# A change to a kernel

A Trainium2 kernel in raw Bass. Each change is traced through the code before it is run; then its result is given, and at the end why.

## The inputs

The reference program's inputs, by name, type and shape:

~~~text
L0_attn_x: float32 [4, 512, 128]
L0_attn_wq: float32 [1024, 128]
L0_attn_bq: float32 [1024]
L0_attn_wk: float32 [1024, 128]
L0_attn_bk: float32 [1024]
L0_attn_wv: float32 [1024, 128]
L0_attn_bv: float32 [1024]
L0_attn_wo: float32 [128, 1024]
L0_attn_bo: float32 [128]
L0_ffn_keys: float32 [16, 128]
L0_ffn_w1: float32 [16, 512, 128]
L0_ffn_b1: float32 [16, 512]
L0_ffn_w2: float32 [16, 128, 512]
L0_ffn_b2: float32 [16, 128]
L0_ffn_rw: float32 [16, 128]
L0_ffn_rb: float32 [16]
L0_c: float32 [4, 128]
L0_wmod: float32 [128, 768]
~~~

## The kernel

This version passes the check below. Parts that the changes do not touch are left out, as marked.

~~~python
import concourse.bass as bass
from concourse import mybir
from contextlib import ExitStack
B, S, E = 4, 512, 128
H, DH = 16, 64
HP = H * DH // 128
TOK = B * S
QT = S // 128
NX, F, TOPK = 16, 512, 4
FT = F // 128
UNITS = HP * B
STEPS = UNITS * QT
WS = 16.0
SCORE_SCALE = DH ** -0.5
EPS = 1e-5
NEG = -1.0e30
LAG = 3
ROUND = float(2 ** 23)
GROUPS = B // 2
ROWS = 2 * S * TOPK
TILES = ROWS // 128 + NX - 1
PT_BLOCKS = 3 * (QT - 1) + QT
# ... lines 23 to 30 stand in the diff
        return ("n", u - 2) if u >= 2 else None
    if i == 2:
        return ("k", u + 2) if u + 2 < UNITS else None
    if hp == 1:
        return ("wo", b - 1, 1) if b else ("bvwo",)
    if hp == 5:
        return ("wo", b, 0)
    if b + 1 < B:
        return {0: None, 2: ("v", b + 1, 0), 3: ("v", b + 1, 1), 4: ("v", b + 1, 2),
                6: ("v", b + 1, 3), 7: ("v", b + 1, 4)}[hp]
# ... lines 41 to 46 stand in the diff
        return ("ln1", b + 1)
    if i == 0 and b and hp in (4, 5):
        return ({4: "ln2", 5: "logit"}[hp], b - 1)
    if i == 1 and b and hp == 6:
        return ("count", b - 1)
    if i == 0 and b == 0 and hp == 4:
        return ("logc",)
    return None
LN_ORDER = [(1, 0), (1, 1), (1, 2), (2, 0), (1, 3), (2, 1), (2, 2), (2, 3)]
LN_AT = {key: n + 1 for n, key in enumerate(LN_ORDER)}
# ... lines 57 to 61 left out
def middle_counts():
# ... lines 63 to 69 left out
    for n, job in enumerate(order):
# ... lines 71 to 73 left out
def adaln_block(nc, x, c_t, wmod, w_qkv, b_qk, bv_t, wo_t, bo_rows, keys_t, rw_t, rb_row, w12, b1_t, b2,
                cos_sin, future, identity, tri, numbers, spare, out):
# ... lines 76 to 80 left out
    JOBS, JOB_AT, JOB_DONE = middle_counts()
    with ExitStack() as ctx:
        def sb(name, shape, dt=f32):
            return ctx.enter_context(nc.sbuf_tensor(name, shape, dt))
        def sem(name):
            return ctx.enter_context(nc.semaphore(name))
# ... lines 87 to 92 left out
        w_hi = sb("w_hi", [128, 3, 1024], f16)
        w_lo = sb("w_lo", [128, 3, 1024], f16)
        wo_sb = sb("wo_sb", [128, HP * E])
        vo = [sb(f"vo{n}", [128, HP, QT, 128]) for n in range(2)]
# ... lines 97 to 100 left out
        def early(cols, dt=f32):
            words = cols if dt == f16 else 2 * cols
            at[0] -= words
            part = fw_flat[:, at[0]:at[0] + words]
            return part if dt == f16 else part.bitcast(dt)
        w_raw = early(3 * 1024)
        future_raw = early(128)
        bv_wide = early(HP * 128).rearrange("p (g e) -> p g e", g=HP)
        wm = early(6 * 128).rearrange("p (m e) -> p m e", m=6)
        silu_b = early(B * 128).rearrange("p (b e) -> p b e", b=B)
        zero = early(2 * E, f16)
# ... lines 112 to 121 stand in the diff
        rope = sb("rope", [128, 2, S])
        bqk = sb("bqk", [128, 2, HP])
        bv_col = sb("bv_col", [128, HP])
        bo_b = sb("bo_b", [128, E])
        c_col = sb("c_col", [128, B])
        c_tmp = sb("c_tmp", [128, B])
        silu_c = sb("silu_c", [128, B])
        mod_t = sb("mod_t", [128, 2, B])
# ... lines 130 to 155 left out
        ones = sb("ones", [128, 128])
        minus = sb("minus", [128, NX])
# ... lines 158 to 160 left out
        ones_h = sb("ones_h", [128, 128], f16)
# ... lines 162 to 180 left out
        part_h = sb("part_h", [2, 128], f16)
# ... lines 182 to 185 left out
        def late(cols, dt=f32):
            words = cols if dt == f32 else cols // 2
            part = vo[0][:, :, :, :].rearrange("p g i d -> p (g i d)")[:, end[0]:end[0] + words]
# ... lines 189 to 198 left out
        y_all = vo[1][:, :, :, :].rearrange("p g i d -> p (g i d)")
# ... lines 200 to 204 left out
        bank = [ctx.enter_context(nc.psum_tensor(f"bank{n}", [128, 512], f32)) for n in range(4)]
        pair = [ctx.enter_context(nc.psum_tensor(f"pair{n}", [128, 2, 512], f32)) for n in range(2)]
        bank += [pair[n // 2][:, n % 2, :] for n in range(4)]
        ld_c, ld_wm, ld_k, ld_b, ld_bv = sem("ld_c"), sem("ld_wm"), sem("ld_k"), sem("ld_b"), sem("ld_bv")
        ld_wv, ld_wqk, ld_wo = sem("ld_wv"), sem("ld_wqk"), sem("ld_wo")
        ld_x = [sem(f"ld_x{b}") for b in range(B)]
        consts, zeroed, cleared, bias_scaled, masks_here = (sem(n) for n in (
            "consts", "zeroed", "cleared", "bias_scaled", "masks_here"))
        silu_e, silu_v, mod_mm, mod_ev, wide_mm, wide_ev = (sem(n) for n in (
            "silu_e", "silu_v", "mod_mm", "mod_ev", "wide_mm", "wide_ev"))
# ... lines 215 to 221 stand in the diff
        score_mm, maxed, exp_done, pt_mm, pt_a, pt_b, pv_mm, o_inv, o_ev = (sem(n) for n in (
            "score_mm", "maxed", "exp_done", "pt_mm", "pt_a", "pt_b", "pv_mm", "o_inv", "o_ev"))
        fw_ld, fw_hi, fw_lo, fw2_ld = sem("fw_ld"), sem("fw_hi"), sem("fw_lo"), sem("fw2_ld")
        half_sum, gated, added = sem("half_sum"), sem("gated"), sem("added")
        tok_norm, tok_scaled, tok_ready, row_hi, row_lo = sem("tok_norm"), sem("tok_scaled"), sem("tok_ready"), sem("row_hi"), sem("row_lo")
        keys_done, shifted, top_exp, w4_ready, taken_ready, slots_ready, owner_ready = (sem(n) for n in (
            "keys_done", "shifted", "top_exp", "w4_ready", "taken_ready", "slots_ready", "owner_ready"))
        b2_hi_done, b2_split, b2_out, b2_here = sem("b2_hi_done"), sem("b2_split"), sem("b2_out"), sem("b2_here")
        scattered = [sem(f"scattered{g}") for g in range(GROUPS)]
        ld_xt = [sem(f"ld_xt{n}") for n in range(XT)]
        up_mm, gelu_done, down_mm, y_ev = (sem(n) for n in (
            "up_mm", "gelu_done", "down_mm", "y_ev"))
        expert_here, meta_here = sem("expert_here"), sem("meta_here")
        ld_meta = [sem(f"ld_meta{n}") for n in range(XT)]
# ... lines 236 to 241 stand in the diff
            return hb[:, b, S:2 * S]
        def rows_of(b):
# ... lines 244 to 250 stand in the diff
            engine.wait_ge(masks_here, 2)
        block = ctx.enter_context(nc.Block())
        @block.sync
        def _(sp):
# ... lines 255 to 269 stand in the diff
            for b in range(1, B):
                load_x(b)
            sp.dma_start(k_t[:, :], keys_t).then_inc(ld_k, 16)
            sp.dma_start(rw_sb[:, :], rw_t).then_inc(ld_k, 16)
            sp.dma_start(rb_sb[:, :], rb_row).then_inc(ld_k, 16)
            sp.dma_start(tri_sb[:, :], tri).then_inc(ld_k, 16)
            sp.dma_start(num[:, :], numbers).then_inc(ld_k, 16)
            sp.dma_start(b1_sb[:, :, :], b1_t).then_inc(ld_k, 16)
# ... lines 278 to 299 left out
            def load_tile(J):
                g, j = divmod(J, TILES)
# ... lines 302 to 323 left out
            for J in range(GROUPS * TILES):
                load_tile(J)
                if J == ADD_UP - 2:
                    sp.wait_ge(mid_free, JOB_DONE[("wo", B - 1, 1)])
# ... lines 328 to 337 left out
        def _(pe):
            mm = nc.tensor.matmul
            def three(dst, a_hi, a_lo, b_hi, b_lo):
                mm(dst, a_hi, b_hi, start=True, stop=False)
                mm(dst, a_hi, b_lo, start=False, stop=False)
                return mm(dst, a_lo, b_hi, start=False, stop=True)
            def take_bank(job):
                n = JOB_AT[job] - 1
                if n:
                    pe.wait_ge(mid_free, JOB_DONE[JOBS[n - 1]])
                else:
                    pe.wait_ge(mod_ev, 1)
            pe.wait_ge(ld_wm, 32)
            pe.wait_ge(silu_v, 1)
            for n in range(2):
                last = mm(bank[0][:, n * B:(n + 1) * B], wm[:, n, :], silu_c[:, :], start=True, stop=True)
            last.then_inc(mod_mm, 1)
            pe.wait_ge(ln_xn, 1)
# ... lines 356 to 373 stand in the diff
                t, part = divmod(k, 2)
# ... lines 375 to 396 stand in the diff
                    project(job[1], "qk".index(kind))
                    return
                take_bank(job)
                if kind == "n":
                    pe.wait_ge(o_inv, job[1] + 1)
                    for i in range(QT):
                        for a in range(2):
                            last = mm(bank[0][a * 64:a * 64 + 64, i * 128:(i + 1) * 128],
                                      row_inv[:, 2 * i + a:2 * i + a + 1].broadcast_to([128, DH]),
                                      ident[:, :], start=True, stop=True)
                elif kind == "ln1":
                    pe.wait_ge(ln_xn, job[1] + 1)
                    for t in range(QT):
                        last = nc.tensor.transpose(bank[0][:, t * 128:(t + 1) * 128], tok_f32[:, t, :], ident[:, :])
# ... lines 411 to 416 stand in the diff
                    pe.wait_ge(ld_wo, 16)
                    for hp in range(HP):
                        last = mm(bank[0][:, 0:E], bv_wide[:, hp, :], wo_sb[:, hp * E:(hp + 1) * E],
                                  start=hp == 0, stop=hp == HP - 1)
                elif kind == "logc":
                    pe.wait_ge(keys_done, 2)
                    mm(bank[0][:, 0:NX], ones[:, :], k_neg[:, :], start=True, stop=False)
                    last = mm(bank[0][:, 0:NX], ones[0:1, :], rb_sb[0:1, :], start=False, stop=True)
                elif kind == "wo":
# ... lines 426 to 428 left out
                    for i in range(QT):
                        toks = slice(i * 128, (i + 1) * 128)
                        for hp in heads:
                            last = mm(bank[0][:, toks], ot[:, hp % 4, toks], wo_sb[:, hp * E:(hp + 1) * E],
                                      start=i == 0 and hp % 4 == 0, stop=hp % 4 == 3, skip_group_check=True)
                elif kind == "ln2":
                    pe.wait_ge(tok_ready, job[1] + 1)
                    for t in range(QT):
                        last = nc.tensor.transpose(bank[0][:, t * 128:(t + 1) * 128], tok_f32[:, t, :], ident[:, :])
                elif kind == "logit":
                    pe.wait_ge(mid_free, JOB_DONE[("ln2", job[1])])
                    for t in range(QT):
                        toks = slice(t * 128, (t + 1) * 128)
                        mm(bank[0][:, t * NX:(t + 1) * NX], h_f32[:, toks], k_w[:, :], start=True, stop=False)
                        last = mm(bank[0][:, t * NX:(t + 1) * NX], mid[:, toks], minus[:, :], start=False, stop=True)
                elif kind == "count":
# ... lines 445 to 448 left out
                    last = mm(every, tri_sb[:, :], part, start=True, stop=False, skip_group_check=True)
                    for t in range(1, QT):
                        last = mm(every[:, t:QT, :], ones_h[:, :], part[:, 0:QT - t, :], start=False, stop=False, skip_group_check=True)
                    if second:
                        for t in range(QT):
                            mm(every, ones_h[:, :], taken[:, 0, t:t + 1, :].broadcast_to([128, QT, NX]),
                               start=False, stop=False, skip_group_check=True)
                        for n in range(2 * QT):
                            last = mm(bank[0][:, QT * NX:(QT + 1) * NX], ones_h[:, :], taken[:, n // QT, n % QT, :],
                                      start=False, stop=n == 2 * QT - 1, skip_group_check=True)
                last.then_inc(mid_ready, 1)
            def scores(u, i):
                g = u * QT + i
                if i == 0:
                    pe.wait_ge(rot_sum, u * 2 + 2)
# ... lines 464 to 472 stand in the diff
                    mm(pair[i % 2][:, a, 0:n], qk[rows, u % 2, 0, i * 128:(i + 1) * 128], qk[rows, u % 2, 1, 0:n],
                       start=True, stop=False, skip_group_check=True)
                for a in range(2):
                    last = mm(pair[i % 2][:, a, n - 128:n], ident_b[:, :], future_b[:, :], start=False, stop=True, skip_group_check=True)
                last.then_inc(score_mm, 1)
            def transposes(g):
                i = g % QT
                for a in range(2):
                    pe.wait_ge(exp_done, g * 2 + a + 1)
                    if g:
                        pe.wait_ge((pt_a, pt_b)[a], g)
                    for j in range(i + 1):
                        last = nc.tensor.transpose(bank[2 + a][:, j * 128:(j + 1) * 128],
                                                   p_sb[i][a][:, j * 128:(j + 1) * 128], ident[:, :])
                    last.then_inc(pt_mm, 1)
            def values(u):
                b, hp = divmod(u, HP)
                pe.wait_ge(pt_a, (u + 1) * QT)
# ... lines 491 to 500 stand in the diff
                                  pt_sb[a][:, 4 * j:3 * j + QT, :], start=j == 0, stop=j == QT - 1, skip_group_check=True)
                last.then_inc(pv_mm, 1)
            for g in range(STEPS + QT):
                u, i = divmod(g, QT)
                if u < UNITS:
                    scores(u, i)
                    if slot_a(u, i):
                        job_on_pe(slot_a(u, i))
# ... lines 509 to 516 left out
            def up(J):
# ... lines 518 to 523 left out
                for f in range(FT):
                    cols = slice(f * 128, (f + 1) * 128)
                    last = three(bank[4 + J % 3][:, cols], w1_now[J % 2][:, 0, cols], w1_now[J % 2][:, 1, cols],
                                 xt[J % XT][:, 0, :], xt[J % XT][:, 1, :])
                last.then_inc(up_mm, 1)
            def down(J):
# ... lines 530 to 534 left out
                dst = bank[2 + J % 2][:, 0:E]
                mm(dst, part_h[:, :], b2_now[J % 4][:, :], start=True, stop=False)
                for f in range(FT):
                    cols = slice(f * 128, (f + 1) * 128)
                    last = mm(dst, g_f32[J % GR][:, cols], w2_now[J % 4][:, cols], start=False, stop=f == FT - 1)
                last.then_inc(down_mm, 1)
            for J in range(GROUPS * TILES + FLAG):
                if J < GROUPS * TILES:
                    up(J)
                if J in TAIL:
                    job_on_pe(TAIL[J])
                if J >= FLAG:
                    down(J - FLAG)
        @block.scalar
        def _(act):
# ... lines 550 to 558 stand in the diff
                else:
                    act.wait_ge(ln_f32, 1)
                A(h_hi(b), h_f32, ACT.Copy).then_inc(ln_hi, 1)
            def unscale(u, m):
                n = 2 * u + m
                if n >= 2:
                    act.wait_ge(rot_sum, n - 1)
                elif n == 0:
                    act.wait_ge(bias_scaled, 1)
                act.wait_ge(mid_ready, JOB_AT[("qk"[m], u)])
                A(raw[m][:, :], bank[0][:, :], ACT.Identity, bias=bqk[:, m, u % HP:u % HP + 1],
                  scale=(-SCORE_SCALE / WS, 1.0 / WS)[m]).then_inc(mid_free, 1)
# ... lines 571 to 599 stand in the diff
                if u:
                    act.wait_ge(pt_mm, 2 * ((u - 1) * QT + i + 1))
                for a in range(2):
                    k = 2 * i + a
                    A(p_sb[i][a][:, 0:n], pair[i % 2][:, a, 0:n], ACT.Exp, bias=row_max[u % 2][:, k:k + 1], scale=-1.0,
                      accum_out=row_sum[u % 2][:, k:k + 1]).then_inc(exp_done, 1)
            def evacuate(g):
                i = g % QT
                act.wait_ge(pt_mm, g * 2 + 1)
                A(pt_sb[0][:, i:4 * i + 1:3, :], bank[2][:, 0:(i + 1) * 128].rearrange("p (j k) -> p j k", k=128), ACT.Copy).then_inc(pt_a, 1)
            def job_on_act(job):
                kind = job[0]
                if kind in ("q", "k"):
                    unscale(job[1], "qk".index(kind))
                elif kind == "n":
                    act.wait_ge(mid_ready, JOB_AT[job])
                    A(ot[:, job[1] % 4, :], bank[0][:, :], ACT.Copy).then_inc(mid_free, 1)
                elif kind == "v":
                    act.wait_ge(mid_ready, JOB_AT[job])
                    dst, src = v_out(job[1], job[2], bank[0][:, :])
                    A(dst, src, ACT.Copy, scale=1.0 / WS).then_inc(mid_free, 1)
                elif kind == "ln2":
                    act.wait_ge(mid_ready, JOB_AT[job])
                    act.wait_ge(ln_lo, min(B, job[1] + 3))
                    A(h_f32, bank[0][:, :], ACT.Copy).then_inc(mid_free, 1)
                    A(mid[:, :], bank[0][:, :], ACT.Square).then_inc(mid_free, 1)
            def row_round(b):
                act.wait_ge(tok_ready, b + 1)
                A(rows_of(b)[:, :, 0:E], tok_f32, ACT.Copy).then_inc(row_hi, 1)
            def top_exps(b):
                act.wait_ge(shifted, b + 1)
                A(w4[:, b, :, :], w4[:, b, :, :], ACT.Exp).then_inc(top_exp, 1)
            def expert_high(e):
# ... lines 633 to 635 left out
                A(fw[:, e, 0, :], stage[:, :], ACT.Copy, scale=WS).then_inc(fw_hi, 1)
            for g in range(STEPS + QT):
                u, i = divmod(g, QT)
                b, hp = divmod(u, HP)
# ... lines 640 to 654 left out
                if b == 0 and hp == 6 and i == 0:
                    act.wait_ge(ld_k, 16 * 7)
                    A(b2_hl[:, 0, :], b2_raw[:, :], ACT.Copy, scale=WS).then_inc(b2_hi_done, 1)
# ... lines 658 to 663 left out
            def gelu(J):
# ... lines 665 to 669 left out
                for f in range(FT):
                    cols = slice(f * 128, (f + 1) * 128)
                    A(g_f32[J % GR][:, cols], bank[4 + J % 3][:, cols], ACT.Gelu, bias=b1_now[J % 3][:, f:f + 1],
                      scale=1.0 / WS).then_inc(gelu_done, 1)
# ... lines 674 to 682 left out
        def _(dve):
# ... lines 684 to 692 left out
            v.memset(ones[:, :], 1.0).then_inc(consts, 1)
            v.memset(half[:, :], -0.5).then_inc(consts, 1)
# ... lines 695 to 699 left out
            step(v.tensor_tensor(silu_c[:, :], c_col[:, :], c_tmp[:, :], ALU.mult))
            v.tensor_copy(silu_b, silu_c[:, :].unsqueeze(2).broadcast_to([128, B, 128])).then_inc(silu_v, 1)
# ... lines 702 to 706 left out
                    v.bn_aggr(mv[:, t, :], stats[:, t, :]).then_inc(dve_own, 1)
                settle(QT)
                v.tensor_scalar_add(var_e[:, :], mv[:, :, 1], EPS).then_inc(ln_var, 1)
            def normalise(ln, b):
                dve.wait_ge(ln_rstd, LN_AT[(ln, b)])
                for t in range(QT):
                    last = v.tensor_scalar(tok_f32[:, t, :], x_tok[:, b * QT + t, :], mv[:, t, 0:1], rstd[:, t:t + 1],
                                           ALU.subtract, ALU.mult)
# ... lines 715 to 724 stand in the diff
            dve.wait_ge(mod_mm, 1)
# ... lines 726 to 737 stand in the diff
                if n >= 2:
                    dve.wait_ge(rot_sum, n - 1)
                dve.wait_ge(mid_free, JOB_DONE[("qk"[m], u)])
                v.memset(waited[:, m:m + 1], 0.0)
                v.stream_shuffle(rot_s[m][:, :], raw[m][:, :], neighbours).then_inc(swapped, 1)
# ... lines 743 to 772 stand in the diff
                                axis=AX.X, op=ALU.min).then_inc(maxed, 1)
            def evacuate(g):
                i = g % QT
                dve.wait_ge(pt_mm, g * 2 + 2)
                v.tensor_copy(pt_sb[1][:, i:4 * i + 1:3, :], bank[3][:, 0:(i + 1) * 128].rearrange("p (j k) -> p j k", k=128)).then_inc(pt_b, 1)
            def invert(u):
                dve.wait_ge(exp_done, u * 8 + 8)
                if u:
                    dve.wait_ge(mid_ready, JOB_AT[("n", u - 1)])
                v.reciprocal(row_inv[:, :], row_sum[u % 2][:, :]).then_inc(o_inv, 1)
            def keep_size(n, part):
                gate, sign = (gate_a, gate_b)[n][:, :, :], mid[:, :].rearrange("p (b e) -> p b e", b=B)
                if part == 0:
                    step(v.tensor_scalar(sign, gate, 0.0, 2.0, ALU.is_ge, ALU.mult))
                elif part == 1:
                    step(v.scalar_tensor_tensor(gate, gate, -1.0, gate, ALU.mult, ALU.max))
                elif part == 2:
                    step(v.tensor_scalar_max(gate, gate, 0.25))
                else:
                    v.scalar_tensor_tensor(gate, sign, -1.0, gate, ALU.add, ALU.mult).then_inc(gates_kept, 1)
            def job_on_dve(job):
                kind = job[0]
                if kind == "n":
                    dve.wait_ge(mid_free, JOB_DONE[job])
                    dve.wait_ge(pv_mm, job[1] + 1)
                    v.tensor_tensor(ot[:, job[1] % 4, :], bank[1][:, :], ot[:, job[1] % 4, :], ALU.mult).then_inc(o_ev, 1)
                elif kind == "ln1":
                    dve.wait_ge(mid_ready, JOB_AT[job])
                    v.tensor_scalar(h_f32, bank[0][:, :], mod_t[:, 1, job[1]:job[1] + 1], mod_t[:, 0, job[1]:job[1] + 1],
                                    ALU.mult, ALU.add).then_inc(mid_free, 1)
                elif kind == "bvwo":
                    dve.wait_ge(mid_ready, JOB_AT[job])
                    v.tensor_tensor(bo_b[:, :], bank[0][:, 0:E], bo_b[:, :], ALU.add).then_inc(mid_free, 1)
                elif kind == "logc":
                    dve.wait_ge(mid_ready, JOB_AT[job])
                    v.tensor_copy(logit_c[:, :], bank[0][:, 0:NX]).then_inc(mid_free, 1)
                elif kind == "wo":
                    b, part = job[1:]
                    dve.wait_ge(mid_ready, JOB_AT[job])
                    src = bank[0][:, :].rearrange("p (i e) -> p i e", i=QT)
                    dst = mid[:, :].rearrange("p (i e) -> p i e", i=QT)
                    if part == 0:
                        if b:
                            dve.wait_ge(added, b)
                        v.tensor_tensor(dst, src, bo_b[:, :].unsqueeze(1).broadcast_to([128, QT, E]), ALU.add).then_inc(mid_free, 1)
                    else:
                        dve.wait_ge(mid_free, JOB_DONE[("wo", b, 0)])
                        v.tensor_tensor(dst, src, dst, ALU.add).then_inc(mid_free, 1)
            def take_logits(b):
                dve.wait_ge(mid_ready, JOB_AT[("logit", b)])
                v.tensor_tensor(logit[:, :, :], bank[0][:, 0:QT * NX].rearrange("p (t x) -> p t x", t=QT),
                                logit_c[:, :].unsqueeze(1).broadcast_to([128, QT, NX]), ALU.add).then_inc(mid_free, 1)
            def choose(b, part):
                each = [128, QT, TOPK, NX]
                if part == 0:
                    dve.wait_ge(mid_free, JOB_DONE[("logit", b)])
# ... lines 829 to 831 left out
                    v.tensor_tensor(w4[:, b, :, :], top[:, :, 0:TOPK], top[:, :, 0:1].broadcast_to([128, QT, TOPK]),
                                    ALU.subtract).then_inc(shifted, 1)
# ... lines 834 to 845 left out
            def weights_of(b, part):
# ... lines 847 to 850 left out
                if part == 0:
# ... lines 852 to 854 left out
                    step(v.tensor_tensor(w4[:, b, :, :], w4[:, b, :, :], w4_sum[:, :].unsqueeze(2).broadcast_to([128, QT, TOPK]),
                                         ALU.mult))
                elif part == 1:
                    dve.wait_ge(row_lo, b + 1)
                    step(v.tensor_tensor(spread[:, :, :, :], hot, w4[:, b, :, :].unsqueeze(3).broadcast_to(each), ALU.mult))
                    step(v.tensor_reduce(rows_of(b)[:, :, 2 * E + 2 * NX:ROW].bitcast(f32),
                                         spread[:, :, :, :].rearrange("p t k x -> p t x k"), axis=AX.X, op=ALU.add))
                else:
                    step(v.tensor_tensor(spread[:, :, :, :], hot, own_row.unsqueeze(3).broadcast_to(each), ALU.mult))
                    step(v.tensor_reduce(back_row[:, :, :], spread[:, :, :, :].rearrange("p t k x -> p t x k"), axis=AX.X, op=ALU.add))
                    v.tensor_copy(rows_of(b)[:, :, 2 * E:2 * E + 2 * NX].bitcast(u32), back_row[:, :, :]).then_inc(w4_ready, 1)
            def ranks(b):
# ... lines 867 to 869 left out
                v.tensor_copy(rank[:, b % 2, :, :], bank[0][:, 0:QT * NX].rearrange("p (t x) -> p t x", t=QT)).then_inc(mid_free, 1)
                dve.wait_ge(mid_free, JOB_DONE[("count", b)])
            def place(g, part):
                grid = tmp[0:1, :, :].rearrange("p a s -> p (a s)")[:, 0:TILES * NX].rearrange("p (j x) -> p j x", j=TILES)
                shape = [1, TILES, NX]
                if part == 0:
                    step(v.tensor_scalar(blocks[:, :], count[:, :], 1.0 / 128, 63.5 / 128, ALU.mult, ALU.add))
                    step(v.tensor_scalar_add(blocks[:, :], blocks[:, :], ROUND))
                    step(v.tensor_scalar_add(blocks[:, :], blocks[:, :], -ROUND))
                elif part == 1:
                    step(v.tensor_tensor_scan(upto[:, :], ones[:, 0:NX], blocks[:, :], 0.0, ALU.mult, ALU.add))
                    step(v.tensor_tensor(first_row[:, :], upto[:, :], blocks[:, :], ALU.subtract))
                    step(v.tensor_scalar(first_row[:, :], first_row[:, :], 128.0, None, ALU.mult))
# ... lines 883 to 889 left out
            def place_rows(g, n, part):
                each = [128, QT, TOPK, NX]
                if part == 0:
                    step(v.tensor_tensor(rank[:, n, :, :], rank[:, n, :, :],
                                         first_row[:, :].unsqueeze(1).broadcast_to([128, QT, NX]), ALU.add))
                    step(v.tensor_tensor(onehot[:, n, :, :, :], onehot[:, n, :, :, :],
                                         rank[:, n, :, :].unsqueeze(2).broadcast_to(each), ALU.mult))
                else:
                    step(v.tensor_reduce(slot_f[:, :, :], onehot[:, n, :, :, :], axis=AX.X, op=ALU.add))
                    v.tensor_copy(slot[:, 2 * g + n, :, :], slot_f[:, :, :]).then_inc(slots_ready, 1)
            def prepare(hp, i):
                if hp == 0 and i == 3:
                    dve.wait_ge(ld_bv, 32)
                    v.tensor_copy(bv_wide, bv_col[:, :].unsqueeze(2).broadcast_to([128, HP, 128])).then_inc(bv_here, 1)
                if hp == 1 and i == 0:
# ... lines 905 to 912 stand in the diff
                    keep_size(1, i)
                if hp == 7 and i == 0:
                    dve.wait_ge(b2_hi_done, 1)
                    v.scalar_tensor_tensor(b2_hl[:, 1, :], b2_raw[:, :], WS, b2_hl[:, 0, :], ALU.mult, ALU.subtract).then_inc(b2_split, 1)
            def follow(b, hp, i):
                at = (hp, i)
                if at == (3, 0):
                    normalise(2, b)
# ... lines 921 to 945 left out
                    place_rows(0, 1, 0)
                else:
                    place_rows(0, 1, 1)
            for g in range(STEPS + QT):
                u, i = divmod(g, QT)
                b, hp = divmod(u, HP)
                if u < UNITS:
                    take_max(u, i)
# ... lines 954 to 959 stand in the diff
                    evacuate(g - LAG)
                if b and u < UNITS and (hp, i) == (2, 3):
                    dve.wait_ge(added, b)
                    statistics(b - 1)
                if i % 2 == 1 and u + 2 < UNITS:
                    rotate(u + 2, i // 2)
                if u >= UNITS:
                    continue
                if i == 2 and u % 2 == 1:
                    e = u // 2
                    dve.wait_ge(fw_hi, e + 1)
                    v.scalar_tensor_tensor(fw[:, e, 1, :], stage[:, :], WS, fw[:, e, 0, :], ALU.mult, ALU.subtract).then_inc(fw_lo, 1)
# ... lines 972 to 986 left out
            def output_rows(J):
# ... lines 988 to 992 left out
                v.tensor_scalar(y_sb[J % YR], bank[2 + J % 2][:, 0:E], gate_now[:, J % YR:J % YR + 1], None,
                                ALU.mult).then_inc(y_ev, 1)
            def add_up(g, n):
# ... lines 996 to 1000 left out
                step(v.tensor_tensor(total, total, gate_b[:, t // QT, :], ALU.mult))
                v.tensor_tensor(x_tok[:, t, :], x_tok[:, t, :], total, ALU.add).then_inc(fin[g], 1)
            experts = {}
            def place_expert(J):
                g, j = divmod(J, TILES)
# ... lines 1006 to 1062 left out
        def _(pool):
# ... lines 1064 to 1069 left out
            def rsqrt(ln, b):
                pool.wait_ge(consts, 2)
                pool.wait_ge(ln_var, LN_AT[(ln, b)])
                g.tensor_tensor(rstd[:, :], var_e[:, :], half[:, :], ALU.pow).then_inc(ln_rstd, 1)
            def rotated(u, m):
                n = 2 * u + m
                pool.wait_ge(swapped, n + 1)
                if u not in SIN_ON_DVE:
                    g.tensor_tensor(rot_s[m][:, :], rot_s[m][:, :], rope[:, 1, :], ALU.mult).then_inc(sin_done, 1)
                g.tensor_tensor(raw[m][:, :], raw[m][:, :], rope[:, 0, :], ALU.mult).then_inc(cos_done, 1)
# ... lines 1080 to 1087 left out
            def tokens_low(b):
                pool.wait_ge(ln_hi, b + 1)
                g.tensor_tensor(h_lo(b), h_f32, h_hi(b), ALU.subtract).then_inc(ln_lo, 1)
            every = [128, QT, E]
            def add_attention(b):
                pool.wait_ge(gates_kept, 1)
                pool.wait_ge(mid_free, JOB_DONE[("wo", b, 1)])
                part = mid[:, :].rearrange("p (t e) -> p t e", t=QT)
                tiles = x_tok[:, b * QT:(b + 1) * QT, :]
                g.tensor_tensor(part, part, gate_a[:, b, :].unsqueeze(1).broadcast_to(every), ALU.mult).then_inc(gated, 1)
# ... lines 1098 to 1104 stand in the diff
                g.tensor_tensor(tok_f32, tok_f32, shift_b[:, b, :].unsqueeze(1).broadcast_to(every), ALU.add).then_inc(tok_ready, 1)
            def rows_low(b):
                pool.wait_ge(row_hi, b + 1)
                g.tensor_tensor(rows_of(b)[:, :, E:2 * E], tok_f32, rows_of(b)[:, :, 0:E], ALU.subtract).then_inc(row_lo, 1)
            def send(group, n, k):
                t = group * 2 * QT + n
                if n == 0 and k == 0:
                    pool.wait_ge(cleared, 32 * GROUPS)
                if k == 0:
                    pool.wait_ge(slots_ready, 2 * group + n // QT + 1)
                    pool.wait_ge(row_lo, 2 * group + n // QT + 1)
                    pool.wait_ge(w4_ready, 2 * group + n // QT + 1)
                b, tile = divmod(t, QT)
                g.indirect_dma_start(out=xg[group], out_offset=bass.IndirectOffsetOnAxis(ap=slot[:, b, tile, k:k + 1], axis=0),
                                     in_=hb_words[:, b, tile * (ROW // 2):(tile + 1) * (ROW // 2)], in_offset=None).then_inc(scattered[group], 16)
            def give(J):
                group = J // TILES
                pool.wait_ge(meta_here, J + 1)
                pool.wait_ge(y_ev, J + 1)
# ... lines 1124 to 1130 stand in the diff
            for u in range(UNITS):
                b, hp = divmod(u, HP)
                for m in range(2):
                    if b + 1 < B and (hp, m) == (0, 0):
                        rsqrt(1, b + 1)
                    if b + 1 < B and (hp, m) == (1, 1):
                        tokens_low(b + 1)
                    if b and (hp, m) == (2, 0):
                        add_attention(b - 1)
# ... lines 1140 to 1162 left out
def kernel(**inputs):
# ... lines 1164 to 1170 left out
    laid = {
        "x": arr("L0_attn_x").reshape(TOK, E),
        "c_t": arr("L0_c").T,
        "wmod": arr("L0_wmod"),
        "w_qkv": np.concatenate([w.T for w in (wq, wk, wv)], axis=1),
        "b_qk": np.stack([v.reshape(HP, 128).T for v in (bq, bk)], axis=1),
# ... lines 1177 to 1187 left out
        "tri": np.triu(np.ones((128, 128), np.float16), 1),
# ... lines 1189 to 1201 left out
    laid["future"] = np.where(key > query, -NEG, 0.0).astype(np.float32)
# ... lines 1203 to 1213 left out
~~~

## The check

Each version is built for the chip and then run in the instruction-level simulator with its race detector on. The run must end, and the outputs must be finite and agree with the reference within bounds. A version can fail by a data race, a semaphore race, a deadlock, NaN or inf, wrong values, a read of memory that it has not written, or a refusal by the build. The simulator fills memory that was never written with NaN and refuses most reads of bytes that still belong to an earlier tile.

## Change 1, to the kernel above

~~~diff
--- before.py
+++ after.py
@@ -23,8 +23,12 @@
 XT, YR, GR = 8, 32, 4
 ROW = 2 * E + 4 * NX
 FLAG = 2
+FIRST_VALUES_A = {(0, 1): 0, (0, 3): 2, (1, 1): 4}
+FIRST_VALUES_B = {(0, 2): 6, (1, 2): 1, (2, 1): 3, (2, 2): 5, (3, 1): 7}
 def slot_a(u, i):
     b, hp = divmod(u, HP)
+    if (u, i) in FIRST_VALUES_A:
+        return ("v", 0, FIRST_VALUES_A[u, i])
     if i == 0:
         return ("q", u + 2) if u + 2 < UNITS else None
     if i == 1:
@@ -41,6 +45,8 @@
     return None
 def slot_b(u, i):
     b, hp = divmod(u, HP)
+    if (u, i) in FIRST_VALUES_B:
+        return ("v", 0, FIRST_VALUES_B[u, i])
     if i == 2 and b + 1 < B and hp in (3, 4, 6):
         return ("v", b + 1, {3: 5, 4: 6, 6: 7}[hp])
     if i == 0 and hp == 1 and b + 1 < B:
@@ -112,10 +118,8 @@
         b2_raw = early(E)[0:NX, :]
         b2_hl = early(2 * E, f16)[0:NX, :].rearrange("x (n e) -> x n e", n=2)
         EARLY_EXPERT = at[0] // (4 * F)
-        gate_a = sb("gate_a", [128, B, E])
-        gate_b = sb("gate_b", [128, B, E])
-        scale_b = sb("scale_b", [128, B, E])
-        shift_b = sb("shift_b", [128, B, E])
+        mods = sb("mods", [128, B, 4, E])
+        gate_a, shift_b, scale_b, gate_b = (mods[:, :, n, :] for n in range(4))
         ident = sb("ident", [128, 128])
         ident_b = sb("ident_b", [128, 128], bf16)
         future_b = sb("future_b", [128, 128], bf16)
@@ -215,7 +219,7 @@
         split_hi, split_lo, dve_own, pool_own = sem("split_hi"), sem("split_lo"), sem("dve_own"), sem("pool_own")
         ln_var, ln_rstd, ln_xn, ln_tr, ln_f32, ln_hi, ln_lo = (sem(n) for n in (
             "ln_var", "ln_rstd", "ln_xn", "ln_tr", "ln_f32", "ln_hi", "ln_lo"))
-        v0_mm, v0_a, v0_v = sem("v0_mm"), sem("v0_a"), sem("v0_v")
+        ld_wqk2, ld_wm2, ld_future, scale_here = sem("ld_wqk2"), sem("ld_wm2"), sem("ld_future"), sem("scale_here")
         bv_here, gates_kept = sem("bv_here"), sem("gates_kept")
         mid_ready, mid_free = sem("mid_ready"), sem("mid_free")
         swapped, sin_done, sin_dve, cos_done, rot_sum = (sem(n) for n in ("swapped", "sin_done", "sin_dve", "cos_done", "rot_sum"))
@@ -236,6 +240,8 @@
         given = [sem(f"given{n}") for n in range(YR)]
         picked = [sem(f"picked{n}") for n in range(2 * QT)]
         fin, stored = [sem(f"fin{g}") for g in range(GROUPS)], sem("stored")
+        w_parts = w_raw.rearrange("p (m e) -> p m e", m=3)
+        QKV_PARTS = [(slice(0, 2), slice(0, 256)), (slice(2, 3), slice(0, 1024)), (slice(0, 2), slice(256, 1024))]
         def h_hi(b):
             return hb[:, b, 0:S]
         def h_lo(b):
@@ -244,7 +250,7 @@
             return hb[:, b, :].rearrange("p (t e) -> p t e", t=QT)
         def early_parts_used(engine):
             engine.wait_ge(cleared, 32 * GROUPS)
-            engine.wait_ge(split_lo, 3)
+            engine.wait_ge(split_lo, 4)
             engine.wait_ge(b2_out, 16)
             engine.wait_ge(wide_mm, 4)
             engine.wait_ge(mid_free, JOB_DONE[("bvwo",)])
@@ -255,15 +261,20 @@
             def load_x(b):
                 sp.dma_start(x_tok[:, b * QT:(b + 1) * QT, :],
                              x[b * S:(b + 1) * S, :].rearrange("(t p) e -> p t e", p=128)).then_inc(ld_x[b], 16)
+            wm_from = wmod.rearrange("p (m e) -> p m e", m=6)
+            w_from = w_qkv.rearrange("p (m e) -> p m e", m=3)
+            w_to = w_raw.rearrange("p (m e) -> p m e", m=3)
             sp.dma_start(c_col[:, :], c_t).then_inc(ld_c, 16)
             load_x(0)
+            sp.dma_start(wm[:, 0:2, :], wm_from[:, 0:2, :]).then_inc(ld_wm, 16)
             sp.dma_start(ident[:, :], identity).then_inc(ld_wm, 16)
-            sp.dma_start(wm, wmod.rearrange("p (m e) -> p m e", m=6)).then_inc(ld_wm, 16)
-            sp.dma_start(w_raw[:, 0:2048], w_qkv[:, 0:2048]).then_inc(ld_wqk, 16)
+            sp.dma_start(w_to[:, 0:2, 0:256], w_from[:, 0:2, 0:256]).then_inc(ld_wqk, 16)
+            sp.dma_start(bqk[:, :, :], b_qk).then_inc(ld_b, 16)
+            sp.dma_start(wm[:, 2:6, :], wm_from[:, 2:6, :]).then_inc(ld_wm2, 16)
             sp.dma_start(rope[:, :, :], cos_sin).then_inc(ld_b, 16)
-            sp.dma_start(bqk[:, :, :], b_qk).then_inc(ld_b, 16)
-            sp.dma_start(w_raw[:, 2048:3072], w_qkv[:, 2048:3072]).then_inc(ld_wv, 16)
-            sp.dma_start(future_raw, future).then_inc(ld_b, 16)
+            sp.dma_start(future_raw, future).then_inc(ld_future, 16)
+            sp.dma_start(w_to[:, 2, :], w_from[:, 2, :]).then_inc(ld_wv, 16)
+            sp.dma_start(w_to[:, 0:2, 256:1024], w_from[:, 0:2, 256:1024]).then_inc(ld_wqk2, 16)
             sp.dma_start(bv_col[:, :], bv_t).then_inc(ld_bv, 16)
             sp.dma_start(bo_b[:, :], bo_rows).then_inc(ld_bv, 16)
             sp.dma_start(wo_sb[:, :], wo_t).then_inc(ld_wo, 16)
@@ -356,18 +367,18 @@
             for t in range(QT):
                 last = nc.tensor.transpose(bank[5][:, t * 128:(t + 1) * 128], tok_f32[:, t, :], ident[:, :])
             last.then_inc(ln_tr, 1)
-            for n, m in enumerate((2, 5, 4, 3)):
-                for b in range(B):
-                    last = mm(bank[1 + n][:, b * E:(b + 1) * E], silu_b[:, b, :], wm[:, m, :], start=True, stop=True)
-                last.then_inc(wide_mm, 1)
+            def spread_mods(b):
+                if b == 0:
+                    pe.wait_ge(ld_wm2, 16)
+                mm(bank[(1, 2, 3, 6)[b]][:, :], silu_b[:, b, :], wm[:, 2:6, :], start=True, stop=True).then_inc(wide_mm, 1)
             def project(u, m):
                 job = ("qk"[m], u)
                 b, hp = divmod(u, HP)
                 take_bank(job)
                 if job == ("q", 0):
                     pe.wait_ge(ln_lo, 1)
-                if u == 0:
-                    pe.wait_ge(split_lo, m + 1)
+                if hp in (0, 2) and b == 0:
+                    pe.wait_ge(split_lo, (1, 3)[hp // 2])
                 cols = slice(hp * 128, hp * 128 + 128)
                 three(bank[0][:, :], w_hi[:, m, cols], w_lo[:, m, cols], h_hi(b), h_lo(b)).then_inc(mid_ready, 1)
             def v_product(b, k, dst):
@@ -375,22 +386,14 @@
                 toks = slice(t * 128, (t + 1) * 128)
                 cols = slice(part * 512, part * 512 + 512)
                 return three(dst, h_hi(b)[:, toks], h_lo(b)[:, toks], w_hi[:, 2, cols], w_lo[:, 2, cols])
-            def first_values(k):
-                if k == 0:
-                    pe.wait_ge(split_lo, 3)
-                if 2 <= k < 6:
-                    pe.wait_ge(wide_ev, k - 1)
-                if k == 1:
-                    pe.wait_ge(ln_f32, 1)
-                if k == 7:
-                    pe.wait_ge(v0_a, 1)
-                v_product(0, k, bank[(7, 5, 1, 2, 3, 4, 6, 7)[k]][:, :]).then_inc(v0_mm, 1)
+            spread_mods(0)
+            spread_mods(1)
             project(0, 0)
             project(0, 1)
-            for k in range(8):
-                first_values(k)
-                if k in (2, 5):
-                    project(1, k // 4)
+            spread_mods(2)
+            spread_mods(3)
+            project(1, 0)
+            project(1, 1)
             def job_on_pe(job):
                 kind = job[0]
                 if kind in ("q", "k"):
@@ -411,6 +414,7 @@
                 elif kind == "v":
                     if job[2] == 0:
                         pe.wait_ge(ln_lo, job[1] + 1)
+                        pe.wait_ge(split_lo, 2)
                     last = v_product(job[1], job[2], bank[0][:, :])
                 elif kind == "bvwo":
                     pe.wait_ge(bv_here, 1)
@@ -464,9 +468,10 @@
                 if g >= 2:
                     pe.wait_ge(exp_done, 2 * g - 2)
                 elif g == 0:
-                    pe.wait_ge(v0_a, 4)
-                    pe.wait_ge(v0_v, 4)
+                    pe.wait_ge(ln_f32, 1)
                     pe.wait_ge(masks_here, 2)
+                else:
+                    pe.wait_ge(wide_ev, 4)
                 n = (i + 1) * 128
                 for a in range(2):
                     rows = slice(a * 64, a * 64 + 64)
@@ -491,10 +496,10 @@
                 pe.wait_ge(pt_b, (u + 1) * QT)
                 if u:
                     pe.wait_ge(o_ev, u)
-                if hp == 0 and b:
+                if hp == 0:
                     pe.wait_ge(mid_free, JOB_DONE[("v", b, 4)])
-                if hp == 4 and b:
-                    pe.wait_ge(mid_free, JOB_DONE[("v", b, 7)])
+                if hp == 4 and b == 0:
+                    pe.wait_ge(mid_free, JOB_DONE[("v", 0, 7)])
                 for j in range(QT):
                     for a in range(2):
                         last = mm(bank[1][a * 64:a * 64 + 64, j * 128:S], vo[b % 2][:, hp, j, a * 64:a * 64 + 64],
@@ -550,9 +555,10 @@
             A = nc.scalar.activation
             act.wait_ge(ld_c, 16)
             A(c_tmp[:, :], c_col[:, :], ACT.Exp, scale=-1.0).then_inc(silu_e, 1)
-            def split_qkv(m):
-                act.wait_ge((ld_wqk, ld_wqk, ld_wv)[m], 16)
-                A(w_hi[:, m, :], w_raw[:, m * 1024:(m + 1) * 1024], ACT.Copy, scale=WS).then_inc(split_hi, 1)
+            def split_qkv(part):
+                act.wait_ge((ld_wqk, ld_wv, ld_wqk2)[part], 16)
+                which, cols = QKV_PARTS[part]
+                A(w_hi[:, which, cols], w_parts[:, which, cols], ACT.Copy, scale=WS).then_inc(split_hi, 1)
             def ln_round(b):
                 if b:
                     act.wait_ge(mid_free, JOB_DONE[("ln1", b)])
@@ -571,29 +577,21 @@
             def v_out(b, k, src):
                 t, part = divmod(k, 2)
                 return vo[b % 2][:, part * 4:part * 4 + 4, t, :], src.rearrange("p (g d) -> p g d", g=4)
+            def keep_mods(b):
+                act.wait_ge(wide_mm, b + 1)
+                A(mods[:, b, :, :], bank[(1, 2, 3, 6)[b]][:, :].rearrange("p (m e) -> p m e", m=4), ACT.Copy).then_inc(wide_ev, 1)
+            split_qkv(0)
             ln_round(0)
-            split_qkv(0)
+            keep_mods(0)
+            unscale(0, 0)
+            unscale(0, 1)
+            keep_mods(1)
             split_qkv(1)
-            unscale(0, 0)
+            keep_mods(2)
+            unscale(1, 0)
+            keep_mods(3)
             split_qkv(2)
-            unscale(0, 1)
-            act.wait_ge(wide_mm, 2)
-            for n, gate in enumerate((gate_a, gate_b)):
-                A(gate[:, :, :], bank[1 + n][:, :].rearrange("p (b e) -> p b e", b=B), ACT.Copy).then_inc(wide_ev, 1)
-            def first_values(k):
-                act.wait_ge(v0_mm, k + 1)
-                dst, src = v_out(0, k, bank[(7, 5, 1, 2, 3, 4, 6, 7)[k]][:, :])
-                A(dst, src, ACT.Copy, scale=1.0 / WS).then_inc(v0_a, 1)
-            act.wait_ge(consts, 1)
-            act.wait_ge(wide_mm, 4)
-            A(scale_b[:, :, :], bank[3][:, :].rearrange("p (b e) -> p b e", b=B), ACT.Identity, bias=ones[:, 0:1]).then_inc(wide_ev, 1)
-            A(shift_b[:, :, :], bank[4][:, :].rearrange("p (b e) -> p b e", b=B), ACT.Copy).then_inc(wide_ev, 1)
-            first_values(0)
-            first_values(2)
-            unscale(1, 0)
-            first_values(4)
             unscale(1, 1)
-            first_values(6)
             def exps(u, i):
                 n = (i + 1) * 128
                 act.wait_ge(maxed, u * QT + i + 1)
@@ -715,10 +713,15 @@
                 last.then_inc((ln_xn, tok_norm)[ln - 1], 1)
             def modulate(b, src):
                 v.tensor_scalar(h_f32, src, mod_t[:, 1, b:b + 1], mod_t[:, 0, b:b + 1], ALU.mult, ALU.add).then_inc(ln_f32, 1)
-            def qkv_low(m):
-                dve.wait_ge(split_hi, m + 1)
-                v.scalar_tensor_tensor(w_lo[:, m, :], w_raw[:, m * 1024:(m + 1) * 1024], WS, w_hi[:, m, :],
-                                       ALU.mult, ALU.subtract).then_inc(split_lo, 1)
+            def qkv_low(part):
+                dve.wait_ge(split_hi, part + 1)
+                which, cols = QKV_PARTS[part]
+                for m in range(which.start, which.stop):
+                    last = v.scalar_tensor_tensor(w_lo[:, m, cols], w_parts[:, m, cols], WS, w_hi[:, m, cols], ALU.mult, ALU.subtract)
+                    if part == 2:
+                        last.then_inc(split_lo, 1)
+                if part < 2:
+                    last.then_inc(split_lo, 1)
             dve.wait_ge(ld_x[0], 16)
             statistics(0)
             normalise(1, 0)
@@ -726,12 +729,11 @@
             v.tensor_copy(mod_t[:, :, :], bank[0][:, 0:2 * B].rearrange("p (m b) -> p m b", m=2)).then_inc(mod_ev, 1)
             dve.wait_ge(mod_ev, 1)
             step(v.tensor_scalar_add(mod_t[:, 1, :], mod_t[:, 1, :], 1.0))
+            qkv_low(0)
             dve.wait_ge(ln_tr, 1)
             modulate(0, bank[5][:, :])
-            qkv_low(0)
             dve.wait_ge(ln_hi, 1)
             v.tensor_tensor(h_lo(0), h_f32, h_hi(0), ALU.subtract).then_inc(ln_lo, 1)
-            qkv_low(1)
             neighbours = [p ^ 1 for p in range(32)]
             def rotate(u, m):
                 n = 2 * u + m
@@ -743,30 +745,14 @@
                 if u in SIN_ON_DVE:
                     dve.wait_ge(swapped, n + 1)
                     v.tensor_tensor(rot_s[m][:, :], rot_s[m][:, :], rope[:, 1, :], ALU.mult).then_inc(sin_dve, 1)
-            def v_out(b, k, src):
-                t, part = divmod(k, 2)
-                return vo[b % 2][:, part * 4:part * 4 + 4, t, :], src.rearrange("p (g d) -> p g d", g=4)
-            def first_values(k):
-                dve.wait_ge(v0_mm, k + 1)
-                dst, src = v_out(0, k, bank[(7, 5, 1, 2, 3, 4, 6, 7)[k]][:, :])
-                v.tensor_scalar(dst, src, 1.0 / WS, None, ALU.mult).then_inc(v0_v, 1)
-            dve.wait_ge(ld_wm, 32)
-            dve.wait_ge(ld_b, 48)
+            dve.wait_ge(ld_b, 32)
             v.tensor_scalar(bqk[:, 0, :], bqk[:, 0, :], -SCORE_SCALE, None, ALU.mult).then_inc(bias_scaled, 1)
+            v.tensor_copy(ident_b[:, :], ident[:, :]).then_inc(masks_here, 1)
+            dve.wait_ge(ld_future, 16)
+            v.tensor_copy(future_b[:, :], future_raw).then_inc(masks_here, 1)
             rotate(0, 0)
-            qkv_low(2)
             rotate(0, 1)
-            first_values(1)
-            first_values(3)
-            v.tensor_copy(ident_b[:, :], ident[:, :]).then_inc(masks_here, 1)
-            v.tensor_copy(future_b[:, :], future_raw).then_inc(masks_here, 1)
-            rotate(1, 0)
-            first_values(5)
-            rotate(1, 1)
-            first_values(7)
-            v.memset(minus[:, :], -1.0).then_inc(consts, 1)
-            v.memset(ones_h[:, :], 1.0).then_inc(consts, 1)
-            v.memset(part_h[:, :], 1.0 / WS).then_inc(consts, 1)
+            qkv_low(1)
             def take_max(u, i):
                 dve.wait_ge(score_mm, u * QT + i + 1)
                 v.tensor_reduce(row_max[u % 2][:, 2 * i:2 * i + 2], pair[i % 2][:, :, 0:(i + 1) * 128],
@@ -905,8 +891,12 @@
                     dve.wait_ge(ld_k, 16 * 7)
                     v.scalar_tensor_tensor(k_w[:, :], k_t[:, :], 2.0, rw_sb[:, :], ALU.mult, ALU.add).then_inc(keys_done, 1)
                     v.scalar_tensor_tensor(k_neg[:, :], k_t[:, :], -1.0, k_t[:, :], ALU.mult, ALU.mult).then_inc(keys_done, 1)
-                if hp == 2 and i == 0:
+                if hp == 1 and i == 2:
                     dve.wait_ge(wide_ev, 4)
+                    v.tensor_scalar_add(scale_b, scale_b, 1.0).then_inc(scale_here, 1)
+                    v.memset(minus[:, :], -1.0).then_inc(consts, 1)
+                    v.memset(ones_h[:, :], 1.0).then_inc(consts, 1)
+                    v.memset(part_h[:, :], 1.0 / WS).then_inc(consts, 1)
                 if hp in (2, 3) and i % 2 == 0:
                     keep_size(0, (hp - 2) * 2 + i // 2)
                 if hp == 4:
@@ -954,6 +944,10 @@
                 job = slot_a(u, i) if u < UNITS else ("n", UNITS - 2) if i == 1 else None
                 if job:
                     job_on_dve(job)
+                if u == 0 and i == 0:
+                    rotate(1, 0)
+                    rotate(1, 1)
+                    qkv_low(2)
                 if i == 2 and u:
                     invert(u - 1)
                 if 0 <= g - LAG < STEPS:
@@ -1098,7 +1092,7 @@
                 pool.wait_ge(gated, b + 1)
                 g.tensor_tensor(tiles, tiles, part, ALU.add).then_inc(added, 1)
             def scale_tokens(b):
-                pool.wait_ge(wide_ev, 4)
+                pool.wait_ge(scale_here, 1)
                 pool.wait_ge(tok_norm, b + 1)
                 g.tensor_tensor(tok_f32, tok_f32, scale_b[:, b, :].unsqueeze(1).broadcast_to(every), ALU.mult).then_inc(tok_scaled, 1)
                 pool.wait_ge(tok_scaled, b + 1)
@@ -1124,7 +1118,7 @@
                 g.indirect_dma_start(out=yk[group], out_offset=bass.IndirectOffsetOnAxis(ap=row_now[:, J % YR:J % YR + 1], axis=0),
                                      in_=y_sb[J % YR], in_offset=None).then_inc(given[J % YR], 16)
             rsqrt(1, 0)
-            pool.wait_ge(ld_b, 48)
+            pool.wait_ge(ld_b, 32)
             for u in range(2):
                 for m in range(2):
                     rotated(u, m)
~~~

### Trace

1. Diff in order.
- Slot tables: `FIRST_VALUES_A/B` place the eight `("v", 0, k)` jobs in bank 0.
- `mods` replaces four tiles; `gate_a, shift_b, scale_b, gate_b` become strided views.
- `v0_*` semaphores go; `ld_wqk2`, `ld_wm2`, `ld_future`, `scale_here` arrive.
- `QKV_PARTS` cuts the weights into three parts; `early_parts_used` waits `split_lo` 4.
- SP: `wm` in two loads, `w_raw` in three, `future` on its own semaphore.
- PE: `spread_mods` writes banks 1, 2, 3, 6; `project` waits (1, 3) at hp 0 and 2; first scores and `values` wait differently.
- ACT: `split_qkv(part)`, `keep_mods`, new prologue order.
- DVE: `qkv_low(part)`, masks, `rotate(1, *)` and `qkv_low(2)` inside g=0; memsets and `scale_b + 1` at (hp 1, i 2).
- Pool: `scale_here` 1, `ld_b` 32.

2. Slots. A gives k=0 at (0,1), 2 at (0,3), 4 at (1,1); B gives 6 at (0,2), 1 at (1,2), 3 at (2,1), 5 at (2,2), 7 at (3,1). All eight occur once. The displaced A entries were None: i=1 gives `("n", u-2)` only for u>=2, and (0,3) has `0: None`. The B places hold no earlier batch-0 job.

3. Does `values` see complete tiles? Unit 0 reads k = 0, 6, 2, 4; k=4 is the last of those, and hp 0 waits for it. Unit 4 waits for k=7, the last odd one. For b>0 the k=4 job is at hp 7, after k=7 at hp 6, so the dropped wait is covered by `mid_free, JOB_DONE[("v", b, 4)]`.

4. `mods`. One matmul per b streams `wm[:, 2:6, :]`, 512 fp32 columns, which the Trainium skill's PSUM page allows as one bank. Order 2,3,4,5 agrees with gate_a, shift, scale, gate_b, as in the old (2,5,4,3) mapping. `pe.wait_ge(ld_wm2, 16)` precedes it. `keep_mods(b)` waits `wide_mm` b+1.

5. Banks. Bank 6 is `pair[1][:, 0, :]`, first scored at g=1, behind `wide_ev` 4. Pair 0 holds bank 5, read by `modulate`; g=0 waits `ln_f32` 1. Transposes into banks 2 and 3 and values into bank 1 come after g=1 on the PE queue, hence after the same `wide_ev` wait.

6. Loads. `ld_b` now counts bqk and rope, 32, waited in full. `ld_wm` counts two loads, 32. DVE lost its own `ld_wm` wait before copying `ident`, yet it waited `ln_tr`, which PE raised after `ld_wm` 32. `future_raw` is read behind `ld_future` 16.

7. Could the prologue deadlock? ACT `split_qkv(0)` feeds DVE `qkv_low(0)`, then `modulate`, then `ln_round`; PE spreads 0 and 1 after `ln_tr`, then projects q0 on `ln_lo` and `split_lo` 1. DVE reaches `bias_scaled`, which frees `unscale(0,0)`. `rotate(0,0)`, `rotate(0,1)` and Pool give `rot_sum` 1 for `unscale(1,0)` and then 2 for `unscale(1,1)`. `qkv_low(1)` needs `split_hi` 2, issued after `keep_mods(1)`. DVE then takes the first maximum, which needs q0, k0 and no `rotate(1)`. No cycle is found.

8. Scale and constants. `scale_b` becomes scale+1 after `wide_ev` 4; Pool waits `scale_here`. `minus` is memset after that increment, but PE reads it in `logit` behind `tok_ready`, which follows DVE's later `normalise(2, b)` through `tok_norm`. Pool's `consts` 2 still counts only ones and half.

9. `split_lo` counts. Part 0: two instructions, increment on the last, value 1. Part 1: value 2. Part 2 has `if part == 2: last.then_inc(split_lo, 1)` inside the m loop: m=0 gives 3, m=1 gives 4. The early-region wait of 4 is consistent. v jobs wait 2, which covers part 1.

10. Does each reader wait for its own part? q0, k0 wait 1; units 0 and 1 use columns 0-255, part 0. `("q", 2)` at g=0 reads `w_lo[:, 0, 256:384]` and waits 3, right. `("k", 2)` at (0,2) reads `w_lo[:, 1, 256:384]`, written by the instruction that makes 4. The code is `(1, 3)[hp // 2]`, with no dependence on m, so it too waits only 3.

11. Is the fourth increment ordered before k2 in another way? `take_bank` waits `mid_free` for `("v", 0, 0)`, evacuated on ACT; its chain is `unscale(2,0)`, `rot_sum` 3, and DVE `rotate(1,0)`, which precedes `qkv_low(2)`. `scores(0,2)` waits `exp_done` 2*2-2 = 2, that is `exps(0,0)`, `maxed` 1, again before `qkv_low(2)`. `scores(0,3)`, whose `exp_done` 4 depends on `take_max(0,1)` after `qkv_low(2)`, is issued after k2.

12. One path would close it: ACT running `exps(0,1)`, behind `maxed` 2, ahead of evacuating v0. Those ACT loop lines are left out, so it is not established. On the printed waits PE can read `w_lo[:, 1, 256:384]` while DVE writes it. The later units' k jobs follow `scores(0,3)`, thus are ordered. In time, the write of DVE's fourth increment probably lands before k2, so the values would look right; the lack of order is what counts.

13. Weighing. Slots, banks, loads and mods close by quoted lines. The remaining fault is k2's wait of 3 against a writer that signals 4, an access with no printed ordering. The forecast is a data race on `w_lo`, with real doubt from the unseen ACT order.

Verdict before the run: it fails with a data race (chance of passing: 40 in 100).

### Result

The version failed with a data race.

~~~text
RaceCondition: Single-core race (core 0)
READ(w_lo) without proper synchronization with prior op WRITE(w_lo) which is DVE instruction #45, but this READ is only synchronized with DVE instructions through #44.
Prior Instruction I-7722 : DVE TensorScalarPtr out=[dt.float16@w_lo_set+1280:[[3072, 128], [1, 768]]] in=[dt.float32@fw_set+14592:[[16384, 128], [1, 768]], 16, dt.float16@w_hi_set+1280:[[3072, 128], [1, 768]]] op0=AluOpType.mult reverse0=False op1=AluOpType.subtract reverse1=False apply_transpose=False is_tensor_scalar_addr=False is_scalar_tensor_tensor=True is_tensor_tensor_scan=False negate_second_output=False  update:S[split_lo]++1
Current Instruction I-704 :  PE Matmult out=[dt.float32@bank0_set:[[512, 128], [1, 512]]] in=[dt.float16@hb_words_set:[[5120, 128], [1, 512]], dt.float16@w_lo_set+1280:[[3072, 128], [1, 128]]] start_tensor_calc=False stop_tensor_calc=True tile_size=(128, 128) tile_position=(0, 0)  update:S[mid_ready]++1
~~~

## Trying a fix

Step 10 of the trace found this: the Matmult reads w_lo at offset 1280, which is 1024 + 256, the k part of ("k", 2), while DVE instruction #45 signals split_lo 4 and `project` waits for 3. The wait has to count m.

~~~diff
--- before.py
+++ after.py
@@ -379,5 +379,5 @@
                     pe.wait_ge(ln_lo, 1)
                 if hp in (0, 2) and b == 0:
-                    pe.wait_ge(split_lo, (1, 3)[hp // 2])
+                    pe.wait_ge(split_lo, (1, 3 + m)[hp // 2])
                 cols = slice(hp * 128, hp * 128 + 128)
                 three(bank[0][:, :], w_hi[:, m, cols], w_lo[:, m, cols], h_hi(b), h_lo(b)).then_inc(mid_ready, 1)
~~~

("q", 2) still waits for 3, and ("k", 2) now waits for 4, the increment of the instruction that writes its columns. Later units follow on the PE queue. The new wait should not deadlock: `qkv_low(2)` needs `split_hi` 3 and the two rotations of unit 1, none of which needs PE work after `project(1, 1)`. What remains is a second fault that the race hid, perhaps in left-out lines around the moved jobs. Chance of passing: 85 in 100.

The patched version passed the check.

The pass confirms that the wait of 4 supplies the missing order; the patched version was not run on a chip. The patch cures the fault and adds only the order that k needs, since q keeps 3. It gives up no part of the change, and no other printed reader needs mending. The forecast's "none of which needs PE work after `project(1, 1)`" leaves out `take_max(0, 0)`, which stands ahead of `qkv_low(2)` on the DVE and needs `scores(0, 0)`. PE issues that before the new wait, so no cycle arises.

## Why change 1 failed

The deciding rule comes from the message: a read must be synchronized with the instruction that wrote the bytes it reads. Before the change one `qkv_low(m)` wrote a whole m, and the wait `split_lo, m + 1` at `u == 0` matched it.

A chip is exposed too: the Trainium skill's architecture page says engines are independent and unsynced access to the same memory is a real hazard. A late write would feed stale `w_lo` bytes to the matmul.

The trace in hindsight. The forecast was right. Steps 9 and 10 decided it and hold: one counts the increments, the other finds the reader that waits for one too few. Step 11 also holds, in removing the other orders through `take_bank` and `scores(0, 2)`.

Step 12 rested on the left-out ACT loop; the result settles that doubt, since the race detector found no covering order through it. Its remark that the write "probably lands before k2" was a guess on timing. The patched version passed, so no second fault showed.

To carry over. When a write that one semaphore increment used to announce is split into pieces with an increment each, list the count each piece reaches and check that every reader is ordered after the piece it reads, by its own wait or by an earlier one that it inherits. Here `("q", 2)` needs 3 and `("k", 2)` needs 4.
